# A change to a kernel

A Trainium2 kernel in raw Bass. Each change is traced through the code before it is run; then its result is given, and at the end why.

## The kernel

This version passes the check below. Parts that the changes do not touch are left out, as marked.

~~~python
from contextlib import ExitStack
import numpy as np
import concourse.bass as bass
from concourse import mybir
F32 = mybir.dt.float32
BF16 = mybir.dt.bfloat16
ALU = mybir.AluOpType
ACT = mybir.ActivationFunctionType
AX_X = mybir.AxisListType.X
P = 128
HEADS = 8
HD = P // HEADS
TAPS = 7
EXPERTS = 8
HID = 64
T = 1024
NT = T // P
HALF = 512
TPH = HALF // P
EPS = 1e-5
BIG = 3.0e38
PRE = 512
VPRE = 64
LOW = -1
TERMS = [1, 2, 4, 8, 16, LOW, 32, 64, 512, 256, 0, 128]
NM = len(TERMS)
M_LOW = TERMS.index(LOW)
M_TILES = TERMS.index(512)
M_128 = TERMS.index(128)
SLOTS, QUADS = 3, 4
CH = 5
N_DMA = 16
N_PSA_FULL, N_PSA_FREE = 16, 14
PSA_V, PSA_V_TOK, PSA_FK_TOK, PSA_SCORES, PSA_SCORES_T, PSA_X, PSA_K, PSA_Q = range(8)
PSA_AHEAD = 2 * 3
N_PRODUCTS = 11
N_PSF_FULL, N_PSF_FREE = 24, 14
N_GATE_STEPS = 24
N_SOFTMAX_STEPS = 5
N_CONV_STEPS = 2 * TAPS - 1
def upto(b, per_batch, n):
    return b * per_batch + n
def filled(b, use, half):
    return upto(b, N_PSA_FULL, PSA_AHEAD + 2 * use + half + 1)
def freed(b, use, half):
    return upto(b, N_PSA_FREE, PSA_AHEAD + 2 * (use - (use > PSA_SCORES_T)) + half + 1)
class Chain:
    def __init__(self, sem, per_batch):
        self.sem, self.per_batch = sem, per_batch
    def start(self, eng, b):
        self.eng, self.b, self.n = eng, b, 0
    def __call__(self, ins):
        self.n += 1
        ins.then_inc(self.sem, 1)
        self.eng.wait_ge(self.sem, upto(self.b, self.per_batch, self.n))
    def done(self):
        assert self.n == self.per_batch, (self.n, self.per_batch)
def block_kernel(nc, x, Wqkv, Wo, conv_w, gate_W, W1, b1, W2, b2, Ws1, bs1, Ws2, bs2, route_scale, out):
    B = x.shape[0]
    x_tok = x.rearrange("b (j p) c -> b p j c", p=P)
    out_tok = out.rearrange("b (j p) c -> b p j c", p=P)
    with ExitStack() as ctx:
        def sb(name, shape, dt=F32):
            return ctx.enter_context(nc.sbuf_tensor(name, shape, dt))
        def psum(name, shape, dt=F32):
            return ctx.enter_context(nc.psum_tensor(name, shape, dt))
        def sem(name):
            return ctx.enter_context(nc.semaphore(name))
# ... lines 69 to 77 left out
        gate_sel = sb("gate_sel", [24, 4, P], BF16)
# ... lines 79 to 93 left out
        x2 = sb("x2", [P, NT, P])
        xn3 = sb("xn3", [P, NT, P])
        fk_tok = sb("fk_tok", [P, NT, P])
        v_tok = sb("v_tok", [P, NT, P])
        bn = sb("bn", [P, NT, 6])
        mv = sb("mv", [P, NT, 2])
        neg_mean = sb("neg_mean", [P, 2, NT])
        var1, rstd1, nmr1 = sb("var1", [P, NT]), sb("rstd1", [P, NT]), sb("nmr1", [P, NT])
        ss2, var2, rstd2 = sb("ss2", [P, NT]), sb("var2", [P, NT]), sb("rstd2", [P, NT])
        ss3, var3, rstd3, nmr3 = sb("ss3", [P, NT]), sb("var3", [P, NT]), sb("rstd3", [P, NT]), sb("nmr3", [P, NT])
        ss4, var4, rstd4 = sb("ss4", [P, NT]), sb("var4", [P, NT]), sb("rstd4", [P, NT])
        squares2, squares3, squares4 = (sb(f"squares{i}", [P, NT, P]) for i in (2, 3, 4))
        logit = sb("logit", [P, NT, NM, HEADS])
# ... lines 107 to 132 left out
        gT = sb("gT", [24, T], BF16)
        hid = sb("hid", [P, CH, T])
        y_out = sb("y_out", [P, NT, P])
        psA = psum("psA", [P, 2, HALF])
        psG = psum("psG", [P, 2, HALF])
        psH = psum("psH", [P, HALF])
        psY = psum("psY", [P, HALF])
        psF = psum("psF", [P, 2, HALF])
# ... lines 141 to 146 left out
        ln1_ready, ln2_ready, ln3_ready, ln4_ready = sem("ln1_ready"), sem("ln2_ready"), sem("ln3_ready"), sem("ln4_ready")
        ln1_step, ln2_step, ln3_step, ln4_step = sem("ln1_step"), sem("ln2_step"), sem("ln3_step"), sem("ln4_step")
        xn_ready, xn_kept = sem("xn_ready"), sem("xn_kept")
# ... lines 150 to 153 left out
        prod_ready, group_summed = sem("prod_ready"), sem("group_summed")
        logit_ready, prob_ready, softmax_step = sem("logit_ready"), sem("prob_ready"), sem("softmax_step")
        shift1_ready, shift2_ready, shift1_used = sem("shift1_ready"), sem("shift2_ready"), sem("shift1_used")
        terms_ready, terms_summed = sem("terms_ready"), sem("terms_summed")
        conv_step, hT_ready, y_ready, yc_ready = sem("conv_step"), sem("hT_ready"), sem("y_ready"), sem("yc_ready")
        ss2_ready, x2_ready, ss3_ready, xn3_ready = sem("ss2_ready"), sem("x2_ready"), sem("ss3_ready"), sem("xn3_ready")
        psF_full, psF_free, gated = sem("psF_full"), sem("psF_free"), sem("gated")
        gate_step = sem("gate_step")
        ss4_ready, out_ready = sem("ss4_ready"), sem("out_ready")
        softmax_chain = Chain(softmax_step, N_SOFTMAX_STEPS)
        gate_chain = Chain(gate_step, N_GATE_STEPS)
        conv_chain = Chain(conv_step, N_CONV_STEPS)
        def bank(tile):
            return tile // TPH, bass.ts(tile % TPH, P)
# ... lines 168 to 188 left out
            def load_next(b):
                sp.wait_ge(xn_ready, upto(b, NT, NT))
                sp.dma_start(x_in[:], x_tok[b + 1]).then_inc(x_in_ld, 16)
            def load_residual(b):
                sp.wait_ge(x2_ready, upto(b, NT, 0))
                sp.dma_start(x_res[:], x_tok[b]).then_inc(x_res_ld, 16)
            def stores(b):
                sp.wait_ge(out_ready, upto(b, NT, NT))
                sp.dma_start(out_tok[b], y_out[:]).then_inc(out_stored, 16)
# ... lines 198 to 205 left out
        N_FFN_LD = 16 * 12
        @block.gpsimd
        def _(pool):
# ... lines 209 to 215 left out
            for e in range(EXPERTS):
                last = nc.gpsimd.memset(first_pref[:, :, e:e + 1], float(EXPERTS - e))
            last.then_inc(pool_set, 1)
            pool.wait_ge(pool_set, 1)
            nc.gpsimd.affine_select(out=ident[:], in_=ident[:], compare_op=ALU.not_equal, fill=1.0, base=0,
                                    pattern=[[-1, P]], channel_multiplier=1).then_inc(pool_set, 1)
# ... lines 222 to 224 left out
            nc.gpsimd.affine_select(out=v, in_=v, compare_op=ALU.is_ge, fill=0.0, base=0,
                                    pattern=[[-HD, HEADS], [0, HD]], channel_multiplier=1).then_inc(pool_set, 1)
            pool.wait_ge(pool_set, 3)
            nc.gpsimd.affine_select(out=head_sel[:], in_=head_sel[:], compare_op=ALU.is_ge, fill=0.0, base=HD - 1,
                                    pattern=[[HD, HEADS]], channel_multiplier=-1)
            nc.gpsimd.affine_select(out=v, in_=v, compare_op=ALU.is_ge, fill=0.0, base=HD - 1,
                                    pattern=[[HD, HEADS], [0, HD]], channel_multiplier=-1).then_inc(pool_set, 1)
            pool.wait_ge(pool_set, 4)
            for s in range(SLOTS):
                nc.gpsimd.tensor_copy(slot_sel[:, s, HEADS * s:HEADS * s + HEADS], head_sel[:])
# ... lines 235 to 241 left out
            for part in range(3):
                v = gate_sel[:].rearrange("r c (a n) -> r c a n", a=2)
                nc.gpsimd.affine_select(out=v, in_=v, compare_op=ALU.not_equal, fill=1.0, base=-EXPERTS * part,
                                        pattern=[[-2, 4], [-1, 2], [0, HID]],
                                        channel_multiplier=1).then_inc(pool_set, 1)
                pool.wait_ge(pool_set, 5 + part)
            nc.gpsimd.memset(kT[:, 0:PRE], 0.0)
            nc.gpsimd.memset(vT[:, 0:VPRE], 0.0).then_inc(consts_ready, 1)
            def rstd_of(var, src, scale, rstd, step, per, n, b):
                nc.gpsimd.tensor_scalar(var[:], src, scale, EPS, ALU.mult, ALU.add).then_inc(step, 1)
                pool.wait_ge(step, upto(b, per, n + 1))
                return nc.gpsimd.tensor_tensor(rstd[:], var[:], neg_half[:], ALU.pow)
            def ln1(b):
                pool.wait_ge(stats1, upto(b, 1, 1))
                if b >= 2:
                    pool.wait_ge(ln3_ready, upto(b - 2, 1, 1))
                nc.gpsimd.tensor_scalar(neg_mean[:, b % 2, :], mv[:, :, 0], -1.0, 0.0, ALU.mult, ALU.add)
                rstd_of(var1, mv[:, :, 1], 1.0, rstd1, ln1_step, 2, 0, b).then_inc(ln1_step, 1)
                pool.wait_ge(ln1_step, upto(b, 2, 2))
                nc.gpsimd.tensor_tensor(nmr1[:], neg_mean[:, b % 2, :], rstd1[:], ALU.mult).then_inc(ln1_ready, 1)
            def conv_start(b, first):
                pool.wait_ge(psA_free, freed(b, PSA_V, 1))
                if first:
                    pool.wait_ge(conv_ld, 16)
                else:
                    pool.wait_ge(hT_ready, upto(b, 2, 0))
                conv_chain.start(pool, b)
                conv_chain(nc.gpsimd.tensor_scalar(convT[:], vT[:, VPRE:VPRE + T], cw[:, TAPS - 1:TAPS], 0.0,
                                                   ALU.mult, ALU.add))
            def conv_taps(b, shifts):
                for shift in shifts:
                    conv_chain(nc.gpsimd.tensor_scalar(tapT[:], vT[:, VPRE - shift:VPRE - shift + T],
                                                       cw[:, TAPS - 1 - shift:TAPS - shift], 0.0,
                                                       ALU.mult, ALU.add))
                    conv_chain(nc.gpsimd.tensor_tensor(convT[:], convT[:], tapT[:], ALU.add))
            def ln2(b):
                pool.wait_ge(ss2_ready, upto(b, 1, 1))
                rstd_of(var2, ss2[:], 1.0 / P, rstd2, ln2_step, 1, 0, b).then_inc(ln2_ready, 1)
            def ln3(b):
                pool.wait_ge(ss3_ready, upto(b, 1, 1))
                rstd_of(var3, ss3[:], 1.0 / P, rstd3, ln3_step, 2, 0, b).then_inc(ln3_step, 1)
                pool.wait_ge(ln3_step, upto(b, 2, 2))
                nc.gpsimd.tensor_tensor(nmr3[:], neg_mean[:, b % 2, :], rstd3[:], ALU.mult).then_inc(ln3_ready, 1)
            def ln4(b):
                pool.wait_ge(ss4_ready, upto(b, 1, 1))
                rstd_of(var4, ss4[:], 1.0 / P, rstd4, ln4_step, 1, 0, b).then_inc(ln4_ready, 1)
            ln1(0)
            for b in range(B + 2):
                if b < B:
                    conv_start(b, b == 0)
                    conv_taps(b, (1, 2))
                if b >= 2:
                    ln4(b - 2)
                if b < B:
                    conv_taps(b, (3, 4))
                if 1 <= b <= B:
                    ln3(b - 1)
                if b < B - 1:
                    ln1(b + 1)
                if b < B:
                    conv_taps(b, (5, 6))
                    conv_chain.done()
                    ln2(b)
        @block.scalar
        def _(act):
            def copy(dst, src):
                return nc.scalar.activation(dst, src, ACT.Copy)
            def evacuate(b, use, half, dst):
                act.wait_ge(psA_full, filled(b, use, half))
                copy(dst, psA[:, half, :]).then_inc(psA_free, 1)
            def normalise1(b):
                act.wait_ge(ln1_ready, upto(b, 1, 1))
                for j in range(NT):
                    nc.scalar.activation(xn[:, j, :], x_in[:, j, :], ACT.Identity, bias=nmr1[:, j:j + 1],
                                         scale=rstd1[:, j:j + 1]).then_inc(xn_ready, 1)
            def keep_normed(b, first):
                if not first:
                    act.wait_ge(yc_ready, upto(b, 2, 0))
                act.wait_ge(xn_ready, upto(b, NT, NT))
                copy(xn_res[:], xn[:]).then_inc(xn_kept, 1)
            def evacuate_x(b):
                for half in range(2):
                    evacuate(b - 1, PSA_X, half, xnT[:, bass.ts(half, HALF)])
            def evacuate_k(b):
                for half in range(2):
                    evacuate(b - 1, PSA_K, half, kT[:, PRE + half * HALF:PRE + (half + 1) * HALF])
            def evacuate_q(b):
                for half in range(2):
                    evacuate(b - 1, PSA_Q, half, qT[:, bass.ts(half, HALF)])
            def features(b):
                act.wait_ge(psA_free, freed(b - 1, PSA_Q, 1))
                nc.scalar.activation(kexp[:], kT[:, PRE:PRE + T], ACT.Exp)
                nc.scalar.activation(fkT[:], kT[:, PRE:PRE + T], ACT.Relu).then_inc(k_feat, 1)
                nc.scalar.activation(qexp[:], qT[:], ACT.Exp)
            def project_v(b, first):
                if not first:
                    act.wait_ge(conv_step, upto(b, N_CONV_STEPS, 0))
                for half in range(2):
                    evacuate(b, PSA_V, half, vT[:, VPRE + half * HALF:VPRE + (half + 1) * HALF])
                nc.scalar.activation(fqT[:], qT[:], ACT.Relu).then_inc(q_feat, 1)
            def token_major(b):
                for half in range(2):
                    evacuate(b, PSA_V_TOK, half, v_tok[:, half * TPH:(half + 1) * TPH, :].rearrange("p j c -> p (j c)"))
                for half in range(2):
                    evacuate(b, PSA_FK_TOK, half, fk_tok[:, half * TPH:(half + 1) * TPH, :].rearrange("p j c -> p (j c)"))
            def scores(b):
                for half in range(2):
                    evacuate(b, PSA_SCORES, half, scoresT[:, bass.ts(half, HALF)])
            def exponentials(b):
                act.wait_ge(logit_ready, upto(b, 1, 1))
                nc.scalar.activation(prob[:], logit[:], ACT.Exp, scale=float(HD) ** -0.5).then_inc(prob_ready, 1)
            def norm2(b):
                for j in range(NT):
                    if j % TPH == 0:
                        act.wait_ge(yc_ready, upto(b, 2, j // TPH + 1))
                    last = nc.scalar.activation(squares2[:, j, :], yc[:, j, :], ACT.Square, accum_out=ss2[:, j:j + 1])
                last.then_inc(ss2_ready, 1)
            def norm3_squares(b):
                for j in range(NT):
                    act.wait_ge(x2_ready, upto(b, NT, j + 1))
                    last = nc.scalar.activation(squares3[:, j, :], x2[:, j, :], ACT.Square, bias=neg_mean[:, b % 2, j:j + 1],
                                                accum_out=ss3[:, j:j + 1])
                last.then_inc(ss3_ready, 1)
            def normalise3(b):
                act.wait_ge(ln3_ready, upto(b, 1, 1))
                for j in range(NT):
                    nc.scalar.activation(xn3[:, j, :], x2[:, j, :], ACT.Identity, bias=nmr3[:, j:j + 1],
                                         scale=rstd3[:, j:j + 1]).then_inc(xn3_ready, 1)
            def from_psF(b, use, rows, dst):
                act.wait_ge(psF_full, upto(b, N_PSF_FULL, use + 1))
                return copy(dst, psF[rows, use % 2, :])
            def gates(b):
                for half in range(2):
                    from_psF(b, half, slice(0, P), x3T[:, bass.ts(half, HALF)]).then_inc(psF_free, 1)
                for half in range(2):
                    from_psF(b, 2 + half, slice(0, P), gate_shared[:, bass.ts(half, HALF)]).then_inc(psF_free, 1)
                act.wait_ge(psF_full, upto(b, N_PSF_FULL, 5))
                nc.scalar.activation(gexp[:], psF[:, 0, 0:NT * EXPERTS].rearrange("p (j e) -> p j e", e=EXPERTS),
                                     ACT.Exp, scale=-1.0).then_inc(psF_free, 1)
            def shared_hidden(b):
                nc.scalar.activation(hid[HID:P, 4, :], gate_shared[HID:P, :], ACT.Gelu, bias=bs1c[HID:P, :])
            def hidden(b, steps):
                for n in steps:
                    c, half = n // 2, n % 2
                    act.wait_ge(psF_full, upto(b, N_PSF_FULL, 6 + n))
                    nc.scalar.activation(hid[:, c, bass.ts(half, HALF)], psF[:, (5 + n) % 2, :], ACT.Gelu,
                                         bias=b1c[:, c:c + 1]).then_inc(psF_free, 1)
            def spread_gates(b):
                act.wait_ge(psF_full, upto(b, N_PSF_FULL, 14))
                parts = psF[0:24, 1, :].bitcast(BF16)
                copy(gT[:], parts)
                copy(hid[0:24, 4, :], parts).then_inc(psF_free, 1)
            def norm4(b):
                for j in range(NT):
                    if j % TPH == 0:
                        act.wait_ge(psF_full, upto(b, N_PSF_FULL, 23 + j // TPH))
                    h, cols = bank(j)
                    last = nc.scalar.activation(squares4[:, j, :], psF[:, h, cols], ACT.Square, accum_out=ss4[:, j:j + 1])
                last.then_inc(ss4_ready, 1)
            normalise1(0)
            evacuate_x(0)
            evacuate_k(0)
            evacuate_q(0)
            features(0)
            for b in range(B + 2):
                attn, hidden_of, out_of, more = b < B, 1 <= b <= B, b >= 2, b < B - 1
                if attn:
                    project_v(b, b == 0)
                    token_major(b)
                    keep_normed(b, b == 0)
                if out_of:
                    spread_gates(b - 2)
                    norm4(b - 2)
                if attn:
                    scores(b)
                if hidden_of:
                    norm3_squares(b - 1)
                if attn:
                    exponentials(b)
                if hidden_of:
                    normalise3(b - 1)
                if more:
                    normalise1(b + 1)
                if hidden_of:
                    if b == 1:
                        act.wait_ge(ffn_ld, N_FFN_LD)
                    gates(b - 1)
                    shared_hidden(b - 1)
                if more:
                    evacuate_x(b + 1)
                if hidden_of:
                    hidden(b - 1, (0, 1))
                if more:
                    evacuate_k(b + 1)
                if hidden_of:
                    hidden(b - 1, (2, 3))
                if more:
                    evacuate_q(b + 1)
                if hidden_of:
                    hidden(b - 1, (4, 5, 6, 7))
                if more:
                    features(b + 1)
                if attn:
                    norm2(b)
        @block.vector
        def _(dve):
            nc.vector.memset(w1[:, 4 * P:5 * P], 0.0).then_inc(w_zeroed, 1)
            nc.vector.memset(w2[:, 4, :], 0.0).then_inc(w_zeroed, 1)
            nc.vector.memset(hid[0:32, 4, :], 1.0)
            nc.vector.memset(hid[32:HID, 4, :], 0.0)
            nc.vector.memset(ksum_sel[:], 0.0).then_inc(zeros_set, 1)
            def stats(b):
                dve.wait_ge(x_in_ld, upto(b, N_DMA, 16))
                for j in range(NT):
                    last = nc.vector.bn_stats(bn[:, j, :], x_in[:, j, :])
                last.then_inc(bn_done, 1)
                dve.wait_ge(bn_done, upto(b, 1, 1))
                for j in range(NT):
                    last = nc.vector.bn_aggr(mv[:, j, :], bn[:, j, :])
                last.then_inc(stats1, 1)
            def centre_weights():
                dve.wait_ge(consts_ready, 1)
                nc.vector.tensor_copy(identb[:], ident[:])
                dve.wait_ge(wo_ld, 16)
                nc.vector.tensor_reduce(row_mean[:, 0:1], wo[:], AX_X, ALU.add)
                dve.wait_ge(ffn_ld, N_FFN_LD)
                nc.vector.tensor_reduce(row_mean[:, 1:1 + CH], w2[:], AX_X, ALU.add).then_inc(w_means, 1)
                dve.wait_ge(w_means, 1)
                nc.vector.tensor_scalar(row_mean[:], row_mean[:], 1.0 / P, None, ALU.mult).then_inc(w_means, 1)
                dve.wait_ge(w_means, 2)
                nc.vector.tensor_scalar(wo[:], wo[:], row_mean[:, 0:1], None, ALU.subtract)
                nc.vector.tensor_tensor(w2[:], w2[:], row_mean[:, 1:1 + CH].unsqueeze(2).to_broadcast([P, CH, P]),
                                        ALU.subtract).then_inc(w_centred, 1)
            def key_features(b):
                dve.wait_ge(k_feat, upto(b, 1, 1))
                nc.vector.scalar_tensor_tensor(out=fkT[:], in0=kexp[:], scalar=1.0, in1=fkT[:], op0=ALU.min,
                                               op1=ALU.add, accum_out=ksum[:]).then_inc(fk_ready, 1)
            def query_features(b):
                dve.wait_ge(q_feat, upto(b, 1, 1))
                nc.vector.scalar_tensor_tensor(out=fqT[:], in0=qexp[:], scalar=1.0, in1=fqT[:], op0=ALU.min,
                                               op1=ALU.add).then_inc(fq_ready, 1)
            def products(b, s):
                if s == 0:
                    dve.wait_ge(psA_free, freed(b - 1, PSA_Q, 1))
                if s == 2:
                    dve.wait_ge(group_summed, upto(b, 2, 1))
                for q in range(QUADS):
                    off = TERMS[SLOTS * q + s]
                    if off == LOW:
                        continue
                    t0 = HALF if off == 512 else 0
                    nc.vector.tensor_tensor(prods[:, QUADS * (s % 2) + q, t0:T], qT[:, t0:T],
                                            kT[:, PRE - off + t0:PRE - off + T], ALU.mult).then_inc(prod_ready, 1)
            def linear_state(b):
                dve.wait_ge(fk_ready, upto(b, 1, 1))
                nc.vector.tensor_scalar(ksum_sel[:, 16:16 + HEADS], head_sel[:], ksum[:], None, ALU.mult)
                dve.wait_ge(kv_summed, upto(b, 1, 1))
                nc.vector.tensor_tensor(kv[:], psY[:, 0:P], head_mask[:], ALU.mult).then_inc(kv_ready, 1)
            def softmax_logits(b):
                dve.wait_ge(psA_full, filled(b, PSA_SCORES_T, 1))
                softmax_chain.start(dve, b)
                pz = psA[:].rearrange("p a (j r) -> p (a j) r", r=P)
                z0 = 32 * (M_LOW // SLOTS) + HEADS * (M_LOW % SLOTS)
                nc.vector.tensor_scalar(zden[:], pz[:, :, z0:z0 + HEADS], 1e-6, None, ALU.add)
                for half in range(2):
                    ins = nc.vector.tensor_tensor(
                        logit[:, half * TPH:(half + 1) * TPH].rearrange("p j (q s) h -> p (j q) (s h)", s=SLOTS),
                        psA[:, half, :].rearrange("p (r c) -> p r c", c=32)[:, :, 0:SLOTS * HEADS],
                        mask[:, half * TPH:(half + 1) * TPH].rearrange("p j (q s) h -> p (j q) (s h)", s=SLOTS),
                        ALU.add)
                    ins.then_inc(scores_read, 1)
                dve.wait_ge(scores_read, upto(b, 2, 2))
                softmax_chain(nc.vector.tensor_reduce(top[:], logit[:].rearrange("p j m h -> p j h m"), AX_X, ALU.max))
                nc.vector.tensor_tensor(logit[:], logit[:], top[:].unsqueeze(2).to_broadcast([P, NT, NM, HEADS]),
                                        ALU.subtract).then_inc(logit_ready, 1)
            def softmax_weights(b):
                dve.wait_ge(prob_ready, upto(b, 1, 1))
                softmax_chain(nc.vector.tensor_reduce(den[:], prob[:].rearrange("p j m h -> p j h m"), AX_X, ALU.add))
                softmax_chain(nc.vector.reciprocal(rden[:], den[:]))
                softmax_chain(nc.vector.tensor_tensor(wgt[:], prob[:],
                                                      rden[:].unsqueeze(2).to_broadcast([P, NT, NM, HEADS]),
                                                      ALU.mult))
                softmax_chain(nc.vector.reciprocal(wgt[:, :, M_LOW, :], zden[:]))
                softmax_chain.done()
# ... lines 526 to 548 left out
            def add_conv(b, half):
                dve.wait_ge(terms_summed, upto(b, NT, TPH * (half + 1)))
                dve.wait_ge(conv_step, upto(b, N_CONV_STEPS, N_CONV_STEPS))
                cols = bass.ts(half, HALF)
                nc.vector.tensor_tensor(hT[:, cols], psH[:], convT[:, cols], ALU.add).then_inc(hT_ready, 1)
# ... lines 554 to 559 left out
            def residual(b):
                dve.wait_ge(x_res_ld, upto(b, N_DMA, 16))
                dve.wait_ge(ln2_ready, upto(b, 1, 1))
                for j in range(NT):
                    if b:
                        dve.wait_ge(out_ready, upto(b - 1, NT, j + 1))
                    nc.vector.scalar_tensor_tensor(out=x2[:, j, :], in0=yc[:, j, :], scalar=rstd2[:, j:j + 1],
                                                   in1=x_res[:, j, :], op0=ALU.mult, op1=ALU.add).then_inc(x2_ready, 1)
            def gates(b, part):
                bc = [P, NT, EXPERTS]
# ... lines 570 to 573 left out
                if part == 0:
                    dve.wait_ge(psF_free, upto(b, N_PSF_FREE, 5))
                    ch.start(dve, b)
                    ch(ts(den_, gexp[:], 1.0, None, ALU.add))
# ... lines 578 to 601 left out
                ch(nc.vector.tensor_copy(gparts[:, :, 1, :], rest))
                ch(tt(cand, rest, gparts[:, :, 1, :], ALU.subtract))
                ch(nc.vector.tensor_copy(gparts[:, :, 2, :], cand))
                ch.done()
            def gate_hidden(b, steps):
                for n in steps:
                    c, half = n // 2, n % 2
                    cols = bass.ts(half, HALF)
                    dve.wait_ge(psF_full, upto(b, N_PSF_FULL, 15 + n))
                    nc.vector.tensor_tensor(hid[:, c, cols], hid[:, c, cols], psF[:, n % 2, :],
                                            ALU.mult).then_inc(gated, 1)
            def finish(b, first):
                if not first:
                    dve.wait_ge(out_stored, upto(b, N_DMA, 0))
                dve.wait_ge(ln4_ready, upto(b, 1, 1))
                for j in range(NT):
                    h, cols = bank(j)
                    nc.vector.scalar_tensor_tensor(out=y_out[:, j, :], in0=psF[:, h, cols], scalar=rstd4[:, j:j + 1],
                                                   in1=x2[:, j, :], op0=ALU.mult, op1=ALU.add).then_inc(out_ready, 1)
            stats(0)
            dve.wait_ge(consts_ready, 1)
            dve.wait_ge(zeros_set, 1)
            for b in range(B + 2):
                attn, hidden_of, out_of = b < B, 1 <= b <= B, b >= 2
                if attn:
                    key_features(b)
                    products(b, 0)
                    query_features(b)
                if out_of:
                    gate_hidden(b - 2, range(0, 4))
                if attn:
                    products(b, 1)
                if out_of:
                    gate_hidden(b - 2, range(4, 8))
                if attn:
                    linear_state(b)
                    products(b, 2)
                if b == 0:
                    centre_weights()
                if out_of:
                    finish(b - 2, b == 2)
                if hidden_of:
                    residual(b - 1)
                if attn:
                    softmax_logits(b)
                if b < B - 1:
                    stats(b + 1)
                if attn:
                    softmax_weights(b)
                for j in range(NT):
                    if attn:
                        weigh(b, j)
                        if j == TPH:
                            add_conv(b, 0)
                        if j == TPH + 1:
                            add_normed(b, 0)
                    if hidden_of and 5 <= j <= 7:
                        gates(b - 1, j - 5)
                if attn:
# ... lines 661 to 663 left out
        def _(pe):
# ... lines 665 to 680 left out
            def project(b, use, part):
                for half in range(2):
                    claim_psA(b, use, half)
                    pe.matmul(psA[:, half, :], wqkv[:, bass.ts(part, P)], xnT[:, bass.ts(half, HALF)],
                              start=True, stop=True).then_inc(psA_full, 1)
            def turn_x(b):
                pe.wait_ge(xn_ready, upto(b, NT, NT))
                turn(b - 1, PSA_X, lambda j: xn[:, j, :])
            def project_k(b):
                project(b - 1, PSA_K, 1)
            def project_q(b):
                project(b - 1, PSA_Q, 0)
            def project_v(b):
                project(b, PSA_V, 2)
            def token_major(b):
                turn(b, PSA_V_TOK, lambda j: vT[:, VPRE + j * P:VPRE + (j + 1) * P])
                pe.wait_ge(fk_ready, upto(b, 1, 1))
                turn(b, PSA_FK_TOK, lambda j: fkT[:, bass.ts(j, P)])
            def linear_state(b, first):
                if not first:
                    pe.wait_ge(yc_ready, upto(b, 2, 0))
                pe.wait_ge(psA_free, freed(b, PSA_FK_TOK, 1))
                for j in range(NT):
                    ins = pe.matmul(psY[:, 0:P], fk_tok[:, j, :], v_tok[:, j, :], start=(j == 0), stop=(j == NT - 1))
                ins.then_inc(kv_summed, 1)
            def sum_heads(b, s):
                pe.wait_ge(prod_ready, upto(b, N_PRODUCTS, min(4 * (s + 1), N_PRODUCTS)))
                if s == 2:
                    pe.wait_ge(fq_ready, upto(b, 1, 1))
                    pe.wait_ge(kv_ready, upto(b, 1, 1))
                for half in range(2):
                    if s == 0:
                        claim_psA(b, PSA_SCORES, half)
                    cols = bass.ts(half, HALF)
                    for q in range(QUADS):
                        off = TERMS[SLOTS * q + s]
                        none = off == 512 and half == 0
                        if none:
                            continue
                        low = off == LOW
                        last = s == 2 or (TERMS[SLOTS * q + 2] == 512 and half == 0 and s == 1)
                        ins = pe.matmul(psA[32 * q:32 * q + 32, half, :], ksum_sel[:] if low else slot_sel[:, s, :],
                                        fqT[:, cols] if low else prods[:, QUADS * (s % 2) + q, cols],
                                        start=(s == 0), stop=last)
                    if s == 2:
                        ins.then_inc(psA_full, 1)
                if s < 2:
                    ins.then_inc(group_summed, 1)
            def turn_scores(b):
                turn(b, PSA_SCORES_T, lambda j: scoresT[:, bass.ts(j, P)])
            def shift(b, j, first):
                if not (first and j == 0):
                    pe.wait_ge(shift1_used, upto(b, NT, j))
                for m in range(4):
                    t = VPRE + j * P - TERMS[m]
                    ins = pe.transpose(psG[:, 0, bass.ts(m, P)], vT[:, t:t + P], ident[:])
                ins.then_inc(shift1_ready, 1)
                if not (first and j == 0):
                    pe.wait_ge(terms_ready, upto(b, NT, j))
                for m in range(4, 8):
                    dst = psG[:, 1, bass.ts(m - 4, P)]
                    if TERMS[m] == LOW:
                        ins = pe.matmul(dst, fqT[:, bass.ts(j, P)], kv[:], start=True, stop=True)
                    else:
                        t = VPRE + j * P - TERMS[m]
                        ins = pe.transpose(dst, vT[:, t:t + P], ident[:])
                ins.then_inc(shift2_ready, 1)
            def sum_terms(b, j, first):
                pe.wait_ge(terms_ready, upto(b, NT, j + 1))
                if j % TPH == 0 and not (first and j == 0):
                    pe.wait_ge(hT_ready, upto(b, 2, j // TPH))
                live = [m for m, off in enumerate(TERMS) if off < P or off // P <= j]
                for m in live:
                    ins = pe.matmul(psH[:, bass.ts(j % TPH, P)], terms[:, j % 2, m, :], ident[:], is_transpose=True,
                                    start=(m == live[0]), stop=(m == live[-1]))
                ins.then_inc(terms_summed, 1)
            def output(b, half):
                pe.wait_ge(hT_ready, upto(b, 2, half + 1))
                if half:
                    pe.wait_ge(yc_ready, upto(b, 2, 1))
                for j in range(TPH * half, TPH * (half + 1)):
                    ins = pe.matmul(psY[:, bass.ts(j % TPH, P)], hT[:, bass.ts(j, P)], wo[:], start=True, stop=True)
                ins.then_inc(y_ready, 1)
            def turn_x3(b, first):
                pe.wait_ge(xn3_ready, upto(b, NT, NT))
                for j in range(NT):
                    h, cols = bank(j)
                    if j % TPH == 0 and not first:
                        pe.wait_ge(out_ready, upto(b, NT, TPH * (h - 1)))
                    ins = pe.transpose(psF[:, h, cols], xn3[:, j, :], ident[:])
                    if j % TPH == TPH - 1:
                        ins.then_inc(psF_full, 1)
            def logits(b):
                for half in range(2):
                    pe.wait_ge(psF_free, upto(b, N_PSF_FREE, half + 1))
                    pe.matmul(psF[:, half, :], w1[:, 4 * P:5 * P], x3T[:, bass.ts(half, HALF)],
                              start=True, stop=True).then_inc(psF_full, 1)
            def turn_logits(b):
                pe.wait_ge(psF_free, upto(b, N_PSF_FREE, 4))
                for j in range(NT):
                    ins = pe.transpose(psF[:, 0, bass.ts(j, EXPERTS)], gate_shared[0:EXPERTS, bass.ts(j, P)],
                                       ident[0:EXPERTS, 0:EXPERTS])
                ins.then_inc(psF_full, 1)
            def hidden(b, steps):
                for n in steps:
                    c, half = n // 2, n % 2
                    pe.wait_ge(psF_free, upto(b, N_PSF_FREE, max(4, 4 + n)))
                    pe.matmul(psF[:, (5 + n) % 2, :], w1[:, bass.ts(c, P)], x3T[:, bass.ts(half, HALF)],
                              start=True, stop=True).then_inc(psF_full, 1)
            def spread_gates(b):
                pe.wait_ge(gate_step, upto(b, N_GATE_STEPS, N_GATE_STEPS))
                pe.wait_ge(psF_free, upto(b, N_PSF_FREE, 12))
                parts = psF[0:24, 1, :].bitcast(BF16)
                for j in range(NT):
                    ins = pe.transpose(parts[:, bass.ts(j, P)], gparts[:, j].rearrange("p a e -> p (a e)"), identb[:])
                ins.then_inc(psF_full, 1)
            def gate_steps(b, steps):
                for n in steps:
                    c, half = n // 2, n % 2
                    if n == 0:
                        pe.wait_ge(psF_free, upto(b, N_PSF_FREE, 14))
                    if n >= 2:
                        pe.wait_ge(gated, upto(b, 8, n - 1))
                    pe.matmul(psF[:, n % 2, :], gate_sel[:, c, :], gT[:, bass.ts(half, HALF)],
                              start=True, stop=True).then_inc(psF_full, 1)
            def experts_out(b, tiles):
                for j in tiles:
                    h, cols = bank(j)
                    if j == 0:
                        pe.wait_ge(gated, upto(b, 8, 8))
                    for c in range(CH):
                        ins = pe.matmul(psF[:, h, cols], hid[:, c, bass.ts(j, P)], w2[:, c, :],
                                        start=(c == 0), stop=(c == CH - 1))
                    if j % TPH == TPH - 1:
                        ins.then_inc(psF_full, 1)
            pe.wait_ge(consts_ready, 1)
            pe.wait_ge(wqkv_ld, 16)
# ... lines 818 to 820 left out
            for b in range(B + 2):
                attn, hidden_of, out_of, more = b < B, 1 <= b <= B, b >= 2, b < B - 1
                if attn:
                    project_v(b)
                    token_major(b)
                    linear_state(b, b == 0)
                if out_of:
                    spread_gates(b - 2)
                    gate_steps(b - 2, range(0, 4))
                if attn:
                    sum_heads(b, 0)
                if out_of:
                    gate_steps(b - 2, range(4, 8))
                if attn:
                    sum_heads(b, 1)
                if out_of:
                    experts_out(b - 2, range(NT))
                if attn:
                    sum_heads(b, 2)
                    turn_scores(b)
                if b == 0:
                    pe.wait_ge(w_centred, 1)
                for j in range(NT):
                    if attn:
                        shift(b, j, b == 0)
                        if j:
                            sum_terms(b, j - 1, b == 0)
                        if j == TPH + 1:
                            output(b, 0)
                    if hidden_of:
                        if j == 1:
                            turn_x3(b - 1, b == 1)
                        if j == 2:
                            logits(b - 1)
                        if j == 3:
                            turn_logits(b - 1)
                        if j >= 4:
                            hidden(b - 1, (2 * j - 8, 2 * j - 7))
                    if more:
                        if j == 3:
                            turn_x(b + 1)
                        if j == 4:
                            project_k(b + 1)
                        if j == 5:
                            project_q(b + 1)
                if attn:
                    sum_terms(b, NT - 1, b == 0)
                    output(b, 1)
_INS = ['L0_attn_x', 'L0_attn_Wqkv', 'L0_attn_Wo', 'L0_attn_conv_w', 'L0_ffn_gate_W', 'L0_ffn_W1', 'L0_ffn_b1',
        'L0_ffn_W2', 'L0_ffn_b2', 'L0_ffn_Ws1', 'L0_ffn_bs1', 'L0_ffn_Ws2', 'L0_ffn_bs2', 'L0_ffn_route_scale']
def kernel(**inputs):
    import concourse.bacc as bacc
    from concourse.bass_utils import run_bass_kernel_spmd
    nc = bacc.Bacc("TRN2", target_bir_lowering=False, num_devices=1)
    arrays, args = {}, []
    for name in _INS:
        a = np.ascontiguousarray(inputs[name])
        if a.ndim == 0:
            a = a.reshape(1)
        arrays[name] = a
        args.append(nc.dram_tensor(name, a.shape, mybir.dt.from_np(a.dtype), kind="ExternalInput").ap())
    shape = inputs['L0_attn_x'].shape
    args.append(nc.dram_tensor("out", shape, F32, kind="ExternalOutput").ap())
    block_kernel(nc, *args)
    r = run_bass_kernel_spmd(nc, [arrays], core_ids=[0])
    return r.results[0]["out"]
~~~

## The check

Each version is built for the chip and then run in the instruction-level simulator with its race detector on. The run must end, and the outputs must be finite and agree with the reference within bounds. A version can fail by a data race, a semaphore race, a deadlock, NaN or inf, wrong values, a read of memory that it has not written, or a refusal by the build. The simulator fills memory that was never written with NaN and refuses most reads of bytes that still belong to an earlier tile.

## Change 1, to the kernel above

~~~diff
--- before.py
+++ after.py
@@ -34,7 +34,7 @@
 PSA_V, PSA_V_TOK, PSA_FK_TOK, PSA_SCORES, PSA_SCORES_T, PSA_X, PSA_K, PSA_Q = range(8)
 PSA_AHEAD = 2 * 3
 N_PRODUCTS = 11
-N_PSF_FULL, N_PSF_FREE = 24, 14
+N_PSF_FULL, N_PSF_FREE = 16, 14
 N_GATE_STEPS = 24
 N_SOFTMAX_STEPS = 5
 N_CONV_STEPS = 2 * TAPS - 1
@@ -157,7 +157,8 @@
         terms_ready, terms_summed = sem("terms_ready"), sem("terms_summed")
         conv_step, hT_ready, y_ready, yc_ready = sem("conv_step"), sem("hT_ready"), sem("y_ready"), sem("yc_ready")
         ss2_ready, x2_ready, ss3_ready, xn3_ready = sem("ss2_ready"), sem("x2_ready"), sem("ss3_ready"), sem("xn3_ready")
-        psF_full, psF_free, gated = sem("psF_full"), sem("psF_free"), sem("gated")
+        psF_full, psF_free = sem("psF_full"), sem("psF_free")
+        gate_spread, gated = sem("gate_spread"), sem("gated")
         gate_step = sem("gate_step")
         ss4_ready, out_ready = sem("ss4_ready"), sem("out_ready")
         softmax_chain = Chain(softmax_step, N_SOFTMAX_STEPS)
@@ -289,15 +290,13 @@
             for b in range(B + 2):
                 if b < B:
                     conv_start(b, b == 0)
-                    conv_taps(b, (1, 2))
+                    conv_taps(b, (1, 2, 3, 4))
+                if b < B - 1:
+                    ln1(b + 1)
                 if b >= 2:
                     ln4(b - 2)
-                if b < B:
-                    conv_taps(b, (3, 4))
                 if 1 <= b <= B:
                     ln3(b - 1)
-                if b < B - 1:
-                    ln1(b + 1)
                 if b < B:
                     conv_taps(b, (5, 6))
                     conv_chain.done()
@@ -311,6 +310,8 @@
                 copy(dst, psA[:, half, :]).then_inc(psA_free, 1)
             def normalise1(b):
                 act.wait_ge(ln1_ready, upto(b, 1, 1))
+                if b:
+                    act.wait_ge(xn_kept, upto(b - 1, 1, 1))
                 for j in range(NT):
                     nc.scalar.activation(xn[:, j, :], x_in[:, j, :], ACT.Identity, bias=nmr1[:, j:j + 1],
                                          scale=rstd1[:, j:j + 1]).then_inc(xn_ready, 1)
@@ -391,13 +392,13 @@
                 parts = psF[0:24, 1, :].bitcast(BF16)
                 copy(gT[:], parts)
                 copy(hid[0:24, 4, :], parts).then_inc(psF_free, 1)
-            def norm4(b):
-                for j in range(NT):
-                    if j % TPH == 0:
-                        act.wait_ge(psF_full, upto(b, N_PSF_FULL, 23 + j // TPH))
+            def norm4(b, half):
+                act.wait_ge(psF_full, upto(b, N_PSF_FULL, 15 + half))
+                for j in range(half * TPH, (half + 1) * TPH):
                     h, cols = bank(j)
                     last = nc.scalar.activation(squares4[:, j, :], psF[:, h, cols], ACT.Square, accum_out=ss4[:, j:j + 1])
-                last.then_inc(ss4_ready, 1)
+                if half:
+                    last.then_inc(ss4_ready, 1)
             normalise1(0)
             evacuate_x(0)
             evacuate_k(0)
@@ -410,39 +411,32 @@
                     token_major(b)
                     keep_normed(b, b == 0)
                 if out_of:
-                    spread_gates(b - 2)
-                    norm4(b - 2)
+                    norm4(b - 2, 0)
                 if attn:
                     scores(b)
+                if more:
+                    normalise1(b + 1)
+                if attn:
+                    exponentials(b)
+                if out_of:
+                    norm4(b - 2, 1)
+                if more:
+                    evacuate_x(b + 1)
+                    evacuate_k(b + 1)
+                    evacuate_q(b + 1)
+                    features(b + 1)
                 if hidden_of:
                     norm3_squares(b - 1)
-                if attn:
-                    exponentials(b)
-                if hidden_of:
                     normalise3(b - 1)
-                if more:
-                    normalise1(b + 1)
-                if hidden_of:
                     if b == 1:
                         act.wait_ge(ffn_ld, N_FFN_LD)
                     gates(b - 1)
                     shared_hidden(b - 1)
-                if more:
-                    evacuate_x(b + 1)
+                    hidden(b - 1, range(8))
+                if attn:
+                    norm2(b)
                 if hidden_of:
-                    hidden(b - 1, (0, 1))
-                if more:
-                    evacuate_k(b + 1)
-                if hidden_of:
-                    hidden(b - 1, (2, 3))
-                if more:
-                    evacuate_q(b + 1)
-                if hidden_of:
-                    hidden(b - 1, (4, 5, 6, 7))
-                if more:
-                    features(b + 1)
-                if attn:
-                    norm2(b)
+                    spread_gates(b - 1)
         @block.vector
         def _(dve):
             nc.vector.memset(w1[:, 4 * P:5 * P], 0.0).then_inc(w_zeroed, 1)
@@ -605,10 +599,10 @@
                 ch.done()
             def gate_hidden(b, steps):
                 for n in steps:
-                    c, half = n // 2, n % 2
+                    half, c = n // 4, n % 4
                     cols = bass.ts(half, HALF)
-                    dve.wait_ge(psF_full, upto(b, N_PSF_FULL, 15 + n))
-                    nc.vector.tensor_tensor(hid[:, c, cols], hid[:, c, cols], psF[:, n % 2, :],
+                    dve.wait_ge(gate_spread, upto(b, 8, n + 1))
+                    nc.vector.tensor_tensor(hid[:, c, cols], hid[:, c, cols], psG[:, n % 2, :],
                                             ALU.mult).then_inc(gated, 1)
             def finish(b, first):
                 if not first:
@@ -626,31 +620,30 @@
                 if attn:
                     key_features(b)
                     products(b, 0)
-                    query_features(b)
                 if out_of:
                     gate_hidden(b - 2, range(0, 4))
                 if attn:
+                    query_features(b)
                     products(b, 1)
-                if out_of:
-                    gate_hidden(b - 2, range(4, 8))
-                if attn:
                     linear_state(b)
                     products(b, 2)
                 if b == 0:
                     centre_weights()
                 if out_of:
-                    finish(b - 2, b == 2)
-                if hidden_of:
-                    residual(b - 1)
-                if attn:
-                    softmax_logits(b)
+                    gate_hidden(b - 2, range(4, 8))
                 if b < B - 1:
                     stats(b + 1)
                 if attn:
+                    softmax_logits(b)
                     softmax_weights(b)
                 for j in range(NT):
                     if attn:
                         weigh(b, j)
+                    if j == 0 and out_of:
+                        finish(b - 2, b == 2)
+                    if j == 1 and hidden_of:
+                        residual(b - 1)
+                    if attn:
                         if j == TPH:
                             add_conv(b, 0)
                         if j == TPH + 1:
@@ -731,6 +724,8 @@
             def shift(b, j, first):
                 if not (first and j == 0):
                     pe.wait_ge(shift1_used, upto(b, NT, j))
+                if j == 0 and b >= 2:
+                    pe.wait_ge(gated, upto(b - 2, 8, 8))
                 for m in range(4):
                     t = VPRE + j * P - TERMS[m]
                     ins = pe.transpose(psG[:, 0, bass.ts(m, P)], vT[:, t:t + P], ident[:])
@@ -796,18 +791,19 @@
                 ins.then_inc(psF_full, 1)
             def gate_steps(b, steps):
                 for n in steps:
-                    c, half = n // 2, n % 2
+                    half, c = n // 4, n % 4
                     if n == 0:
                         pe.wait_ge(psF_free, upto(b, N_PSF_FREE, 14))
+                        pe.wait_ge(terms_ready, upto(min(b + 2, B), NT, 0))
                     if n >= 2:
                         pe.wait_ge(gated, upto(b, 8, n - 1))
-                    pe.matmul(psF[:, n % 2, :], gate_sel[:, c, :], gT[:, bass.ts(half, HALF)],
-                              start=True, stop=True).then_inc(psF_full, 1)
+                    pe.matmul(psG[:, n % 2, :], gate_sel[:, c, :], gT[:, bass.ts(half, HALF)],
+                              start=True, stop=True).then_inc(gate_spread, 1)
             def experts_out(b, tiles):
                 for j in tiles:
                     h, cols = bank(j)
-                    if j == 0:
-                        pe.wait_ge(gated, upto(b, 8, 8))
+                    if j % TPH == 0:
+                        pe.wait_ge(gated, upto(b, 8, 4 * h + 4))
                     for c in range(CH):
                         ins = pe.matmul(psF[:, h, cols], hid[:, c, bass.ts(j, P)], w2[:, c, :],
                                         start=(c == 0), stop=(c == CH - 1))
@@ -825,19 +821,24 @@
                     token_major(b)
                     linear_state(b, b == 0)
                 if out_of:
-                    spread_gates(b - 2)
                     gate_steps(b - 2, range(0, 4))
                 if attn:
                     sum_heads(b, 0)
                 if out_of:
+                    experts_out(b - 2, range(0, 4))
+                if attn:
+                    sum_heads(b, 1)
+                    sum_heads(b, 2)
+                if out_of:
                     gate_steps(b - 2, range(4, 8))
                 if attn:
-                    sum_heads(b, 1)
+                    turn_scores(b)
                 if out_of:
-                    experts_out(b - 2, range(NT))
-                if attn:
-                    sum_heads(b, 2)
-                    turn_scores(b)
+                    experts_out(b - 2, range(4, 8))
+                if more:
+                    turn_x(b + 1)
+                    project_k(b + 1)
+                    project_q(b + 1)
                 if b == 0:
                     pe.wait_ge(w_centred, 1)
                 for j in range(NT):
@@ -848,24 +849,23 @@
                         if j == TPH + 1:
                             output(b, 0)
                     if hidden_of:
-                        if j == 1:
+                        if j == 4:
                             turn_x3(b - 1, b == 1)
-                        if j == 2:
+                        if j == 5:
                             logits(b - 1)
-                        if j == 3:
+                        if j == 6:
                             turn_logits(b - 1)
-                        if j >= 4:
-                            hidden(b - 1, (2 * j - 8, 2 * j - 7))
-                    if more:
-                        if j == 3:
-                            turn_x(b + 1)
-                        if j == 4:
-                            project_k(b + 1)
-                        if j == 5:
-                            project_q(b + 1)
+                            hidden(b - 1, range(0, 2))
+                        if j == 7:
+                            hidden(b - 1, range(2, 5))
                 if attn:
                     sum_terms(b, NT - 1, b == 0)
+                if hidden_of:
+                    hidden(b - 1, range(5, 8))
+                if attn:
                     output(b, 1)
+                if hidden_of:
+                    spread_gates(b - 1)
 _INS = ['L0_attn_x', 'L0_attn_Wqkv', 'L0_attn_Wo', 'L0_attn_conv_w', 'L0_ffn_gate_W', 'L0_ffn_W1', 'L0_ffn_b1',
         'L0_ffn_W2', 'L0_ffn_b2', 'L0_ffn_Ws1', 'L0_ffn_bs1', 'L0_ffn_Ws2', 'L0_ffn_bs2', 'L0_ffn_route_scale']
 def kernel(**inputs):
~~~

### Trace

1. The diff in order.
 - `N_PSF_FULL` goes from 24 to 16.
 - New semaphore `gate_spread`.
 - Pool loop: taps (1,2,3,4) together, then `ln1(b + 1)`, `ln4(b - 2)`, `ln3(b - 1)`, taps (5,6). Touches `neg_mean`, `ln1_ready`, `ln3_ready`, `ln4_ready`.
 - `normalise1` gains a wait on `xn_kept`.
 - `norm4` is split by half and waits `psF_full` 15 and 16.
 - ACT loop: `normalise1(b + 1)` and the x/k/q evacuations come before `norm3_squares(b - 1)`; `spread_gates(b - 1)` ends the iteration.
 - DVE: `gate_hidden` goes half-major, reads `psG` and waits `gate_spread`; `stats(b + 1)` precedes `softmax_logits`; `finish` moves to j=0, `residual` to j=1.
 - PE: `shift` gains a `gated` wait; `gate_steps` writes `psG`; `experts_out` waits per half; the next batch's projections come before the shift loop; the x3/hidden work comes later; `spread_gates(b - 1)` comes last.

2. `psF_full` count per batch: `turn_x3` gives 1 and 2, `logits` 3 and 4, `turn_logits` 5, `hidden` n=0..7 gives 6..13, `spread_gates` 14, `experts_out` 15 and 16. The total is 16. For batch 0 the first fourteen come in PE iteration 1 and the last two in iteration 2 before `turn_x3(1)`, so batch 1 starts at 17. ACT waits for 6+n, 14 and 15+half, all matching. `psF_free` is 2+2+1+8+1 = 14, also matching.

3. Are psF banks reused early? `hidden` n uses bank (5+n)%2 and waits free 4+n. n=2 uses bank 1 and waits 6, which is the evacuation of n=0. `spread_gates` writes bank 1 and waits 12, which covers n=6. `gate_steps` n=0 waits 14, so both banks are evacuated before `experts_out`. `turn_x3(b-1)` waits `out_ready` 8(b-1)-4 for bank 0 and 8(b-1) for bank 1, supplied by `finish(b-2)`. That in turn follows `ln4_ready` and both `norm4` halves. These reuses are ordered.

4. psG is shared with `shift`. In iteration b=2, `gate_steps(0)` waits `terms_ready` upto(2,8,0)=16, all sixteen tiles of batches 0 and 1. Parts of `weigh` are left out, so exactly which of its reads precede this count is not settled here. In the other direction, `shift(2,0)` waits `gated` >= 8, after DVE has read both banks. Within the steps, n=2 waits `gated` 1 and n=7 waits 6, so each bank is consumed before reuse. In drain iteration b=B+1, min(b-2+2,B)=B gives 8B, which is reachable.

5. Half-major gating: n=0..3 gates c=0..3 of half 0 and n=4..7 half 1. `experts_out` tiles 0..3 wait `gated` 4, tiles 4..7 wait 8. Each tile's columns lie in the gated half. `gT` and `hid[0:24,4]` come from the ACT copies that signal psF_free 14, which `gate_steps` waits for. `psG[:, n % 2, :]` is a PSUM input to VectorE beside an SBUF input, so there is one PSUM tensor input, as the Trainium skill's PSUM page permits.

6. Does ACT overwrite `hid` or `gT` while batch b-2 is in use? `hidden(b-1)` waits psF_full values whose matmuls are issued after `experts_out(b-2)`. The TensorE page states matmuls complete in program order, so those reads are over. `spread_gates(b-1)` on ACT comes later still.

7. The added `xn_kept` wait: in iteration b, `normalise1(b+1)` waits for b+1, incremented by `keep_normed(b)` earlier on the same ACT queue. It is reachable and orders the read of `xn` before its overwrite.

8. PE against DVE near the end of the loop: DVE `gates(b-1,0)` at j=5 needs psF_free 5, hence PE `turn_logits` at j=6. PE reaches that with `terms_ready` 6 from `weigh` 0..5, and `weigh(5)` precedes the gates call. `add_normed(b,0)` at j=5 is left out; PE `output(b,0)` is at j=5 as well. No cycle shows in the printed lines.

9. The Pool order. Could `ln1(b + 1)` need something later on its own queue? The function holds `if b >= 2: pool.wait_ge(ln3_ready, upto(b - 2, 1, 1))`. The only increment of `ln3_ready` is the last line of `ln3`, once per batch, on Pool.
 - Before the loop: `ln1(0)`, no such wait.
 - Iteration 0: `ln1(1)`, argument 1, no such wait. `ln3` is not called.
 - Iteration 1, when B >= 3: `ln1(2)` waits `ln3_ready` >= upto(0,1,1) = 1. `ln3(0)` is the first call that raises the semaphore to 1. In the new code it stands after `ln1(b + 1)` in this same iteration. The value is still 0.
 - Iteration b in general: `ln1(b + 1)` needs b, whereas the calls already issued, `ln3(0)..ln3(b-2)`, give b-1.
 In the old order `ln3(b - 1)` came first, so the count was met.

10. Does anything else raise it, or can Pool pass the wait? `wait_ge` blocks Pool's own stream, and the `ln3` increment is an instruction behind it in that stream. ACT and DVE only wait on or feed `ss3_ready`; neither increments `ln3_ready`. So Pool stops in iteration 1 at `ln1(2)` on every schedule.

11. What follows: `ln1_ready` for batch 2 never comes, so ACT stops at `normalise1(2)`, before `norm3_squares(0)`. Pool also never issues taps (5,6), so DVE's `add_conv(1, 0)`, waiting `conv_step` 26, would be starved too. The moved ACT order independently puts `normalise1(b+1)` ahead of `norm3_squares(b-1)`. Even the cross-engine path to `ss3_ready(0)` therefore runs through the stuck `ln1(2)`.

12. The wait guards `neg_mean[:, b % 2, :]`: batch 2 reuses slot 0, which `norm3_squares(0)` and `ln3(0)` still read. Two slots do not cover the new order, and the surviving wait turns that reuse into a stop rather than an overwrite.

13. Does the shape let it escape? The batch count is `x.shape[0]` and is not printed. With B <= 2, `ln1(2)` is never issued and this cycle is absent. The b % 2 slots and the `b >= 2` branch were written for longer runs. With B >= 3 nothing avoids the stop.

14. Weighing: the psF counts, psG sharing and half gating close on their printed waits, apart from the unseen reads of `weigh`. The Pool self-wait on `ln3_ready` is certain for B >= 3 and comes in iteration 1, before any psG gate work of iteration 2. The forecast is a deadlock, with the unprinted batch count as the main doubt.

Verdict before the run: it deadlocks (chance of passing: 4 in 100).

### Result

The version deadlocked.

~~~text
DeadlockException: Deadlock detected!
simulate(): machine quiescent with 27 timeline(s) still parked — deadlock:
  core 0 I-1070: parked on SemWait { wait: SyncWait { sync_type: semaphore, id: 137, ant_name: Some("prob_ready"), wait_mode: sem_ge_imm, wait_value: Some(2), wait_reg: None }, receive_overhead_ns: 7 }
  core 0 I-2108: parked on SemWait { wait: SyncWait { sync_type: semaphore, id: 123, ant_name: Some("xn_ready"), wait_mode: sem_ge_imm, wait_value: Some(24), wait_reg: None }, receive_overhead_ns: 12 }
  core 0 I-237: parked on SemWait { wait: SyncWait { sync_type: semaphore, id: 117, ant_name: Some("ln3_ready"), wait_mode: sem_ge_imm, wait_value: Some(1), wait_reg: None }, receive_overhead_ns: 35 }
[cut]
~~~

## Trying a fix

Step 9 found it: I-237, parked on ln3_ready >= 1, is Pool in ln1(2). xn_ready 24 and prob_ready 2 follow from ACT stopping at normalise1(2); the list is cut. A third neg_mean slot, guarded by ln3(b - 3), keeps the early ln1 and normalise1; restoring Pool's order alone cannot.

~~~diff
--- before.py
+++ after.py
@@ -98,5 +98,5 @@
         bn = sb("bn", [P, NT, 6])
         mv = sb("mv", [P, NT, 2])
-        neg_mean = sb("neg_mean", [P, 2, NT])
+        neg_mean = sb("neg_mean", [P, 3, NT])
         var1, rstd1, nmr1 = sb("var1", [P, NT]), sb("rstd1", [P, NT]), sb("nmr1", [P, NT])
         ss2, var2, rstd2 = sb("ss2", [P, NT]), sb("var2", [P, NT]), sb("rstd2", [P, NT])
@@ -255,10 +255,10 @@
             def ln1(b):
                 pool.wait_ge(stats1, upto(b, 1, 1))
-                if b >= 2:
-                    pool.wait_ge(ln3_ready, upto(b - 2, 1, 1))
-                nc.gpsimd.tensor_scalar(neg_mean[:, b % 2, :], mv[:, :, 0], -1.0, 0.0, ALU.mult, ALU.add)
+                if b >= 3:
+                    pool.wait_ge(ln3_ready, upto(b - 3, 1, 1))
+                nc.gpsimd.tensor_scalar(neg_mean[:, b % 3, :], mv[:, :, 0], -1.0, 0.0, ALU.mult, ALU.add)
                 rstd_of(var1, mv[:, :, 1], 1.0, rstd1, ln1_step, 2, 0, b).then_inc(ln1_step, 1)
                 pool.wait_ge(ln1_step, upto(b, 2, 2))
-                nc.gpsimd.tensor_tensor(nmr1[:], neg_mean[:, b % 2, :], rstd1[:], ALU.mult).then_inc(ln1_ready, 1)
+                nc.gpsimd.tensor_tensor(nmr1[:], neg_mean[:, b % 3, :], rstd1[:], ALU.mult).then_inc(ln1_ready, 1)
             def conv_start(b, first):
                 pool.wait_ge(psA_free, freed(b, PSA_V, 1))
@@ -283,5 +283,5 @@
                 rstd_of(var3, ss3[:], 1.0 / P, rstd3, ln3_step, 2, 0, b).then_inc(ln3_step, 1)
                 pool.wait_ge(ln3_step, upto(b, 2, 2))
-                nc.gpsimd.tensor_tensor(nmr3[:], neg_mean[:, b % 2, :], rstd3[:], ALU.mult).then_inc(ln3_ready, 1)
+                nc.gpsimd.tensor_tensor(nmr3[:], neg_mean[:, b % 3, :], rstd3[:], ALU.mult).then_inc(ln3_ready, 1)
             def ln4(b):
                 pool.wait_ge(ss4_ready, upto(b, 1, 1))
@@ -361,5 +361,5 @@
                 for j in range(NT):
                     act.wait_ge(x2_ready, upto(b, NT, j + 1))
-                    last = nc.scalar.activation(squares3[:, j, :], x2[:, j, :], ACT.Square, bias=neg_mean[:, b % 2, j:j + 1],
+                    last = nc.scalar.activation(squares3[:, j, :], x2[:, j, :], ACT.Square, bias=neg_mean[:, b % 3, j:j + 1],
                                                 accum_out=ss3[:, j:j + 1])
                 last.then_inc(ss3_ready, 1)
~~~

In iteration b, ln1(b + 1) now needs ln3(b - 2), issued one iteration earlier, and batches b - 1, b and b + 1 hold distinct slots. The cost is 32 bytes per partition. The printed waits show no second cycle. The main doubt is the left-out SP order: load_next(b) must not stand behind stores(b - 2), because stats(b + 1) now precedes finish(b - 2). The left-out reads in weigh are a smaller doubt. A pass is likely. Chance of passing: 77 in 100.

The patched version passed the check.

The pass confirms that three `neg_mean` slots with the wait moved to `b - 3` remove the stop; the patched version was not run on a chip. The patch cures the fault and keeps both early calls, giving up 32 bytes per partition. The five edits ran together, so none is proven alone. The forecast's doubts about SP's order and `weigh` concerned left-out lines, and the check met no fault there. No further place to mend shows.

## Why change 1 failed

The deciding rule comes from the code: a wait cannot be met by an increment behind it in its own stream. Before the change, `ln3(b - 1)` came first on Pool and `norm3_squares(b - 1)` preceded `normalise1(b + 1)` on ACT, so the two slots sufficed. A chip would hang too (not run). The Trainium skill's page on debugging hangs lists unsatisfiable semaphore waits as a cause.

The trace in hindsight. The forecast of a deadlock was right, by the real cause. Step 9 decided it, and the consequences in step 11 fit the parked waits on ACT's results.

Step 10 is false in "ACT and DVE only wait on or feed `ss3_ready`": the printed DVE code touches neither `ss3_ready` nor `ln3_ready`, and feeds `x2_ready`. The conclusion stands, since only `ln3` increments `ln3_ready`.

Step 13's doubt is settled: `ln1(2)` is issued only with B at least 3. Steps 4 and 8 rested partly on the left-out `weigh` and `add_normed`; the patched version passed without a change there.

To carry over. When calls are reordered on one engine's queue, check for each semaphore wait that a moved call holds, or that an increment has moved past, with real batch numbers, that the increments it needs do not now stand behind it on that same queue. Follow the waits through the other engines too: here, with Pool's order alone restored, `ln3(0)` would need `norm3_squares(0)`, which stands behind `normalise1(2)` on ACT, and that waits for `ln1(2)`. When work for a later batch moves ahead of an earlier batch's last reader, recount the buffer slots and the distance in the guarding wait together.
